# A change to a kernel

A Trainium2 kernel in raw Bass. Each change is traced through the code before it is run; then its result is given, and at the end why.

## The inputs

From the reference program:

~~~python
kernel_name = 'mk_xattn_seq_d1_seqx_r2_d9de99'
~~~

The reference program's inputs, by name, type and shape:

~~~text
x: float32 [16, 512, 1024]
ctx_2048: float32 [16, 512, 1024]
L0_xattn_theta_w: float32 [256, 512]
L0_xattn_theta_b: float32 [256]
L0_xattn_phi_w: float32 [256, 512]
L0_xattn_phi_b: float32 [256]
L0_xattn_g_w: float32 [256, 512]
L0_xattn_g_b: float32 [256]
L0_xattn_w_w: float32 [512, 256]
L0_xattn_w_b: float32 [512]
L0_xattn_bn_gamma: float32 [512]
L0_xattn_bn_beta: float32 [512]
L0_xattn_bn_mean: float32 [512]
L0_xattn_bn_var: float32 [512]
~~~

## The kernel

This version passes the check below.

~~~python
from contextlib import ExitStack
import concourse.bass as bass
from concourse import mybir
F32 = mybir.dt.float32
F32R = mybir.dt.float32r
BF16 = mybir.dt.bfloat16
ALU = mybir.AluOpType
ACT = mybir.ActivationFunctionType
P = 128
EPS = 1e-5
def xattn_kernel(nc, x, ctx_in, theta_w, theta_b, phi_w, phi_b, g_w, g_b, w_w, w_b,
                 bn_gamma, bn_beta, bn_mean, bn_var, out):
    B, C, N = x.shape
    CI = theta_w.shape[0]
    KC = C // P
    KI = CI // P
    HALF = 512
    NH = N // HALF
    CH = N // P
    QT = 4
    QN = N // QT
    NK = C // 32
    RING = 4
    assert CH * 32 == QN and NH * HALF == N
    HELD = [(0, 0), (0, 1), (0, 2), (1, 1), (1, 2), (1, 3), (2, 2), (2, 3), (3, 0), (3, 3)]
    UPPER = len(HELD) * P
    BANK_SPAN = [(0, 3 * P), (3 * P, 6 * P), (6 * P, UPPER)]
    LOWER = [(3, 2), (0, 3), (1, 0), (2, 1), (3, 1), (2, 0)]
    TURNED_EARLY = [(0, 0, 0), (1, 1, 0), (2, 2, 0), (3, 1, 1), (4, 2, 1), (6, 2, 2), (8, 0, 3)]
    TURNED_LATE = [(5, 3, 1), (7, 3, 2), (9, 3, 3)]
    LAST_OF_BANK = (2, 5, 9)
    PLAIN = [(0, 3, 0), (3, 6, 5), (6, 9, 10), (9, 10, 15)]
    T_BANK = [0, 1, 2, 0]
    Q_BANK = [1, 2]
    T_ORDER = [2, 3, 1, 0]
    NW = 5
    NO = KC * NH
    NT = KI * NH
    with ExitStack() as ctx:
        def sb(name, shape, dt=F32):
            return ctx.enter_context(nc.sbuf_tensor(name, shape, dt))
        def sem(name):
            return ctx.enter_context(nc.semaphore(name))
        x_sb = [sb(f"x_sb{p}", [P, KC, N]) for p in range(2)]
        ctx_sb = sb("ctx_sb", [P, NK, QN])
        ctxT = sb("ctxT", [P, RING, C])
        ctxT_hi = sb("ctxT_hi", [P, CH, C], F32R)
        ctxT_lo = sb("ctxT_lo", [P, CH, C], F32R)
        x_hi = sb("x_hi", [P, KC, N], F32R)
        x_lo = sb("x_lo", [P, KC, N], F32R)
        th_hi = sb("th_hi", [P, KI, N], F32R)
        th_lo = sb("th_lo", [P, KI, N], F32R)
        gram_hi = sb("gram_hi", [P, UPPER], F32R)
        gram_lo = sb("gram_lo", [P, UPPER], F32R)
        low_hi = sb("low_hi", [P, len(LOWER), P], F32R)
        low_lo = sb("low_lo", [P, len(LOWER), P], F32R)
        stage = sb("stage", [P, UPPER])
        mt = sb("mt", [P, KC, C], F32R)
        q_hi = sb("q_hi", [P, KI, C], F32R)
        q_lo = sb("q_lo", [P, KI, C], F32R)
        wt_hi = sb("wt_hi", [P, KC, CI], F32R)
        wt_lo = sb("wt_lo", [P, KC, CI], F32R)
        wp_hi = sb("wp_hi", [P, KC, CI], F32R)
        wp_lo = sb("wp_lo", [P, KC, CI], F32R)
        z_hi = sb("z_hi", [P, KC, C], F32R)
        z_lo = sb("z_lo", [P, KC, C], F32R)
        phi_nat = sb("phi_nat", [P, KI, C])
        zb_row = sb("zb_row", [P, C])
        bp_row = sb("bp_row", [P, CI])
        ctx_sum = sb("ctx_sum", [P, C])
        sum_hi = sb("sum_hi", [P, C], F32R)
        sum_lo = sb("sum_lo", [P, C], F32R)
        ident = sb("ident", [P, P])
        ident_r = sb("ident_r", [P, P], F32R)
        ones_r = sb("ones_r", [P, P], F32R)
        junk = sb("junk", [P, KI, C], BF16)
        s_col = sb("s_col", [P, KC])
        p1_raw = sb("p1_raw", [P, KI])
        p1 = sb("p1", [P, KI])
        vec_rows = sb("vec_rows", [5 * KC + 3 * KI, P])
        vec_cols = sb("vec_cols", [P, 5 * KC + 3 * KI])
        bt_col, bp_col, bg_col = (vec_cols[:, 5 * KC + i * KI:5 * KC + (i + 1) * KI] for i in range(3))
        nbp_col = sb("nbp_col", [P, KI])
        tmp = sb("tmp", [P, 8, KC])
        const = sb("const", [P, KC])
        scale = sb("scale", [P, KC])
        m_flat = mt[:, :, :].rearrange("p a b -> p (a b)")
        t_hi = mt[:, 0:2, :].rearrange("p a (b c) -> p (a b) c", b=2)
        t_lo = mt[:, 2:4, :].rearrange("p a (b c) -> p (a b) c", b=2)
        g_nat = x_sb[1][:, 0, :].rearrange("p (k c) -> p k c", k=KI)
        w_nat = x_sb[1][:, 1, :].rearrange("p (m c) -> p m c", m=KC)
        wsT = x_sb[1][:, 1, :].rearrange("p (k o) -> p k o", k=KI)
        first_half = x_sb[1][:, 2:4, :].rearrange("p a (b c) -> p (a b) c", b=2)
        theta_nat = stage[:, 0:KI * C].rearrange("p (k c) -> p k c", k=KI)
        bg_wide = zb_row[:, 0:KI * P].rearrange("p (k c) -> p k c", k=KI)
        VECTORS = (w_b, bn_gamma, bn_beta, bn_mean, bn_var, theta_b, phi_b, g_b)
        def load_first_ctx(eng, parts, half):
            src = ctx_in[0].rearrange("(k q) (a n) -> a q k n", q=32, a=QT)
            cols = slice(half * (QN // 2), (half + 1) * (QN // 2))
            for a in parts:
                eng.dma_start(ctx_sb[32 * a:32 * a + 32, :, cols], src[a][:, :, cols]).then_inc(in_first[half], 16)
        def load_vectors(eng, which):
            for i in which:
                v = VECTORS[i]
                row = sum(u.shape[0] // P for u in VECTORS[:i])
                eng.dma_start(vec_rows[row:row + v.shape[0] // P, :],
                              v.rearrange("(m p) -> m p", p=P)).then_inc(in_vec, 16)
        def turned_ctx(b, c):
            return first_half[:, c - RING, :] if first(b) and c >= RING else ctxT[:, c % RING, :]
        gbank = [ctx.enter_context(nc.psum_tensor(f"gbank{i}", [P, HALF], F32)) for i in range(3)]
        wbank = [ctx.enter_context(nc.psum_tensor(f"wbank{i}", [P, HALF], F32)) for i in range(NW)]
        M_BANK = [wbank[4], wbank[0], wbank[4], wbank[0]]
        FIRST_M_BANK = [wbank[4], wbank[0], wbank[1], wbank[2]]
        W_BANK = [wbank[3], wbank[4]]
        TP_BANK = [wbank[0], wbank[1], wbank[2], wbank[3]]
        S_BANK = wbank[3]
        Z_BANK = [wbank[4], wbank[0], wbank[1], wbank[2]]
        ZB_BANK = wbank[3]
        LOW_BANK = [wbank[4], wbank[0]]
        TH_BANK = [[wbank[1], wbank[2]], [wbank[4], wbank[0]]]
        OUT_BANK = [[wbank[1], wbank[2]], [wbank[3], gbank[0]], [wbank[4], wbank[0]], [wbank[1], wbank[2]]]
        in_w1, in_w2, in_w3, in_vec, in_bp = (sem(n) for n in ("in_w1", "in_w2", "in_w3", "in_vec", "in_bp"))
        in_w4 = sem("in_w4")
        in_ctx = sem("in_ctx")
        in_x = [sem(f"in_x{p}") for p in range(2)]
        stored = sem("stored")
        ident_done, ones_done, ident_r_made = sem("ident_done"), sem("ones_done"), sem("ident_r_made")
        vec_step = sem("vec_step")
        vec_turned = sem("vec_turned")
        root_done, scale_made = sem("root_done"), sem("scale_made")
        zb_done, zb_taken = sem("zb_done"), sem("zb_taken")
        in_first = [sem(f"in_first{h}") for h in range(2)]
        first_lo = sem("first_lo")
        first_x_lo, first_x_lo_pool = sem("first_x_lo"), sem("first_x_lo_pool")
        w_scaled, wide_made = sem("w_scaled"), sem("wide_made")
        w_turned, w_taken = sem("w_turned"), sem("w_taken")
        tp_turned, tp_hi_made, tp_taken = sem("tp_turned"), sem("tp_hi_made"), sem("tp_taken")
        z_done, z_hi_made, z_taken = sem("z_done"), sem("z_hi_made"), sem("z_taken")
        ctxT_made = sem("ctxT_made")
        ctxT_hi_made = sem("ctxT_hi_made")
        ctxT_lo_made = sem("ctxT_lo_made")
        ctxT_used = sem("ctxT_used")
        sum_split = sem("sum_split")
        x_hi_made, x_lo_made = sem("x_hi_made"), sem("x_lo_made")
        gram_chunk = sem("gram_chunk")
        gram_row = sem("gram_row")
        m_done, m_made = sem("m_done"), sem("m_made")
        gram_f32 = sem("gram_f32")
        gram_hi_made, gram_lo_made = sem("gram_hi_made"), sem("gram_lo_made")
        low_done, low_hi_made, low_lo_made = (sem(n) for n in ("low_done", "low_hi_made", "low_lo_made"))
        s_done, s_made, s_taken = (sem(n) for n in ("s_done", "s_made", "s_taken"))
        th_done, th_hi_made, th_lo_made = (sem(n) for n in ("th_done", "th_hi_made", "th_lo_made"))
        t_done, t_taken, t_hi_made, t_lo_made = (sem(n) for n in ("t_done", "t_taken", "t_hi_made", "t_lo_made"))
        q_done, q_taken, q_hi_made, q_lo_made = (sem(n) for n in ("q_done", "q_taken", "q_hi_made", "q_lo_made"))
        work_free = sem("work_free")
        out_done = sem("out_done")
        def f(ap):
            return ap.bitcast(F32)
        def held(tile, j, i):
            at = HELD.index((j, i)) * P
            return tile[:, at:at + P]
        def gram_block(up, low, j, i):
            return held(up, j, i) if (j, i) in HELD else low[:, LOWER.index((j, i)), :]
        def gram_bank(place):
            i = min(place // 3, 2)
            at = place * P - BANK_SPAN[i][0]
            return gbank[i][:, at:at + P]
        def first(b):
            return isinstance(b, int) and b == 0
        def batches(eng, body):
            body(0, 0, 0, True, True)
            body(1, 0, 1, True, True)
            with eng.Fori(1, B // 2 - 1) as t:
                body(2 * t, t, 0, True, True)
                body(2 * t + 1, t, 1, True, True)
            body(B - 2, B // 2 - 1, 0, True, False)
            body(B - 1, B // 2 - 1, 1, False, False)
        block = ctx.enter_context(nc.Block())
        @block.sync
        def _(sp):
            def load_ctx(b):
                src = ctx_in[b].rearrange("(k q) (a n) -> a q k n", q=32, a=QT)
                for a in range(QT):
                    sp.dma_start(ctx_sb[32 * a:32 * a + 32, :, :], src[a]).then_inc(in_ctx, 16)
            def load_x(b, par):
                sp.dma_start(x_sb[par][:, :, :], x[b].rearrange("(m p) n -> p m n", p=P)).then_inc(in_x[par], 16)
            load_first_ctx(sp, (0, 1), 0)
            load_vectors(sp, range(0, 4))
            load_first_ctx(sp, (0, 1), 1)
            sp.dma_start(w_nat, w_w.rearrange("(m p) c -> p m c", p=P)).then_inc(in_w1, 16)
            sp.dma_start(theta_nat, theta_w.rearrange("(k p) c -> p k c", p=P)).then_inc(in_w4, 16)
            sp.dma_start(phi_nat[:, :, :], phi_w.rearrange("(k p) c -> p k c", p=P)).then_inc(in_w3, 16)
            load_x(0, 0)
            sp.dma_start(g_nat, g_w.rearrange("(k p) c -> p k c", p=P)).then_inc(in_w2, 16)
            sp.dma_start(bp_row[:, :], phi_b.partition_broadcast(P)).then_inc(in_bp, 16)
            sp.wait_ge(ctxT_made, CH)
            load_ctx(1)
            sp.wait_ge(zb_done, 1)
            sp.wait_ge(first_lo, CH)
            sp.wait_ge(ctxT_used, CH)
            load_x(1, 1)
            def body(b, half, par, nxt, nxt2):
                if nxt2:
                    sp.wait_ge(ctxT_made, CH * b + 2 * CH)
                    load_ctx(b + 2)
                for m in range(KC):
                    sp.wait_ge(work_free, NO * b + NH * (m + 1))
                    sp.dma_start(out[b].rearrange("(m p) n -> m p n", p=P)[m], x_sb[par][:, m, :]).then_inc(stored, 16)
                if nxt2:
                    sp.wait_ge(stored, b * (16 * KC) + 16 * KC)
                    load_x(b + 2, par)
            batches(sp, body)
            sp.wait_ge(stored, 16 * KC * B)
        @block.gpsimd
        def _(pool):
            nc.gpsimd.memset(ident[:, :], 0.0).then_inc(ident_done, 1)
            pool.wait_ge(ident_done, 1)
            nc.gpsimd.affine_select(out=ident[:, :], in_=ident[:, :], compare_op=ALU.not_equal, fill=1.0, base=0,
                                    pattern=[[-1, P]], channel_multiplier=1).then_inc(ident_done, 1)
            nc.gpsimd.memset(ones_r[:, :].bitcast(F32), 1.0).then_inc(ones_done, 1)
            def lo_part(b, c, sem_):
                nc.gpsimd.tensor_tensor(ctxT_lo[:, c, :], turned_ctx(b, c), f(ctxT_hi[:, c, :]),
                                        ALU.subtract).then_inc(sem_, 1)
            def sum_up(b, c):
                src = turned_ctx(b, c)
                if c == 0:
                    nc.gpsimd.tensor_copy(ctx_sum[:, :], src).then_inc(ctxT_used, 1)
                else:
                    pool.wait_ge(ctxT_used, CH * b + c)
                    if c == CH - 1:
                        nc.gpsimd.tensor_tensor(sum_hi[:, :], ctx_sum[:, :], src, ALU.add).then_inc(sum_split, 1)
                    nc.gpsimd.tensor_tensor(ctx_sum[:, :], ctx_sum[:, :], src, ALU.add).then_inc(ctxT_used, 1)
            def sum_rest(b):
                pool.wait_ge(ctxT_used, CH * b + CH)
                pool.wait_ge(sum_split, 2 * b + 1)
                nc.gpsimd.tensor_tensor(sum_lo[:, :], ctx_sum[:, :], f(sum_hi[:, :]), ALU.subtract).then_inc(sum_split, 1)
            def prep_ctx(b):
                pool.wait_ge(sum_split, 2 * b)
                for c in range(CH):
                    pool.wait_ge(ctxT_hi_made, CH * b + (c + 1))
                    lo_part(b, c, ctxT_lo_made)
                    sum_up(b, c)
                sum_rest(b)
            def prep_x(b, par):
                for k in range(KC):
                    pool.wait_ge(x_hi_made, KC * b + (k + 1))
                    nc.gpsimd.tensor_tensor(x_lo[:, k, :], x_sb[par][:, k, :], f(x_hi[:, k, :]),
                                            ALU.subtract).then_inc(x_lo_made, 1)
            for c in range(CH):
                pool.wait_ge(ctxT_hi_made, c + 1)
                lo_part(0, c, first_lo)
            for c in range(CH):
                sum_up(0, c)
            sum_rest(0)
            for k in (2, 3):
                pool.wait_ge(x_hi_made, k + 1)
                nc.gpsimd.tensor_tensor(x_lo[:, k, :], x_sb[0][:, k, :], f(x_hi[:, k, :]),
                                        ALU.subtract).then_inc(first_x_lo_pool, 1)
            def body(b, half, par, nxt, nxt2):
                if nxt:
                    prep_ctx(b + 1)
                    prep_x(b + 1, 1 - par)
            batches(pool, body)
        @block.scalar
        def _(act):
            def hi(dst, src, sem_):
                nc.scalar.activation(dst, src, ACT.Copy).then_inc(sem_, 1)
            def ctx_hi(b, c):
                act.wait_ge(ctxT_made, CH * b + (c + 1))
                hi(ctxT_hi[:, c, :], turned_ctx(b, c), ctxT_hi_made)
            def prep_x(b, half, par):
                act.wait_ge(in_x[par], 16 * half + 16)
                for k in range(KC):
                    hi(x_hi[:, k, :], x_sb[par][:, k, :], x_hi_made)
            load_first_ctx(act, (2, 3), 0)
            load_vectors(act, range(4, 8))
            load_first_ctx(act, (2, 3), 1)
            act.wait_ge(ident_done, 2)
            nc.scalar.activation(tmp[:, 7, :], ident[:, 0:KC], ACT.Sqrt)
            hi(ident_r[:, :], ident[:, :], ident_r_made)
            for c in range(CH):
                ctx_hi(0, c)
                if c == 1:
                    act.wait_ge(vec_step, 2)
                    nc.scalar.activation(tmp[:, 1, :], tmp[:, 0, :], ACT.Sqrt).then_inc(root_done, 1)
            act.wait_ge(scale_made, 1)
            act.wait_ge(in_w1, 16)
            for m in range(KC):
                nc.scalar.activation(w_nat[:, m, :], w_nat[:, m, :], ACT.Identity,
                                     scale=scale[:, m:m + 1]).then_inc(w_scaled, 1)
            def first_x_hi(k):
                hi(x_hi[:, k, :], x_sb[0][:, k, :], x_hi_made)
            def first_gram_hi(i):
                a, z = BANK_SPAN[i]
                act.wait_ge(gram_f32, i + 1)
                hi(gram_hi[:, a:z], stage[:, a:z], gram_hi_made)
            def z_hi_part(j):
                act.wait_ge(z_done, j + 1)
                hi(z_hi[:, j, :], Z_BANK[j][:, :], z_hi_made)
            for i in range(KC):
                act.wait_ge(m_done, min(i + 1, KC - 1))
                if i == KC - 1:
                    act.wait_ge(gram_chunk, CH)
                hi(mt[:, i, :], FIRST_M_BANK[i][:, :], m_made)
            for g, dst in enumerate((wt_hi[:, 0:2, :], wt_hi[:, 2:4, :], wp_hi[:, 0:2, :], wp_hi[:, 2:4, :])):
                act.wait_ge(tp_turned, g + 1)
                hi(dst, TP_BANK[g][:, :].rearrange("p (k c) -> p k c", k=2), tp_hi_made)
            act.wait_ge(in_x[0], 16)
            first_x_hi(0)
            first_gram_hi(0)
            first_gram_hi(1)
            z_hi_part(0)
            first_gram_hi(2)
            first_x_hi(1)
            z_hi_part(1)
            first_x_hi(2)
            z_hi_part(2)
            first_x_hi(3)
            z_hi_part(3)
            def body(b, half, par, nxt, nxt2):
                def next_hi(c):
                    if nxt:
                        act.wait_ge(gram_chunk, CH * b + (c + 1))
                        ctx_hi(b + 1, c)
                def m_rows():
                    for i in range(KC):
                        if i < KC - 1:
                            act.wait_ge(m_done, (KC - 1) * b + (i + 1))
                        else:
                            next_hi(0)
                            act.wait_ge(gram_chunk, CH * b + CH)
                        hi(mt[:, i, :], M_BANK[i][:, :], m_made)
                def gram_hi_parts():
                    for i, (a, z) in enumerate(BANK_SPAN):
                        act.wait_ge(gram_f32, 3 * b + (i + 1))
                        hi(gram_hi[:, a:z], stage[:, a:z], gram_hi_made)
                if not first(b):
                    m_rows()
                    next_hi(1)
                    gram_hi_parts()
                    next_hi(2)
                for g in range(2):
                    act.wait_ge(low_done, 2 * b + (g + 1))
                    hi(low_hi[:, 3 * g:3 * g + 3, :],
                       LOW_BANK[g][:, 0:3 * P].rearrange("p (j c) -> p j c", j=3), low_hi_made)
                if first(b):
                    next_hi(0)
                    next_hi(1)
                    next_hi(2)
                def theta(m):
                    for h in range(NH):
                        act.wait_ge(th_done, NT * b + (NH * m + h + 1))
                        nc.scalar.activation(th_hi[:, m, h * HALF:(h + 1) * HALF], TH_BANK[m][h][:, :],
                                             ACT.Identity, bias=bt_col[:, m:m + 1]).then_inc(th_hi_made, 1)
                next_hi(3)
                theta(0)
                next_hi(4)
                next_hi(5)
                for r, m in enumerate(T_ORDER):
                    act.wait_ge(t_taken, KC * b + (r + 1))
                    hi(t_hi[:, m, :], stage[:, r * CI:(r + 1) * CI], t_hi_made)
                next_hi(6)
                next_hi(7)
                for k in range(KI):
                    act.wait_ge(q_taken, KI * b + (k + 1))
                    hi(q_hi[:, k, :], stage[:, k * C:(k + 1) * C], q_hi_made)
                theta(1)
                if nxt:
                    prep_x(b + 1, half + (1 if par else 0), 1 - par)
            batches(act, body)
        @block.vector
        def _(dve):
            steps = [0]
            def chain(ins):
                steps[0] += 1
                ins.then_inc(vec_step, 1)
                dve.wait_ge(vec_step, steps[0])
            def transpose_chunk(b, c):
                if not first(b):
                    if isinstance(b, int) and b == 1 and c < RING:
                        dve.wait_ge(ctxT_used, c + 1)
                    else:
                        dve.wait_ge(ctxT_used, CH * b + (c + 1 - RING))
                nc.vector.transpose(turned_ctx(b, c).rearrange("p (k q) -> p k q", q=32),
                                    ctx_sb[:, :, 32 * c:32 * c + 32]).then_inc(ctxT_made, 1)
            wb_, gamma_, beta_, mean_, var_ = (vec_cols[:, i * KC:(i + 1) * KC] for i in range(5))
            ve, root, r0, r2, r3, r4, wm = (tmp[:, i, :] for i in range(7))
            dve.wait_ge(in_first[0], 16 * QT)
            transpose_chunk(0, 0)
            dve.wait_ge(vec_turned, 1)
            chain(nc.vector.tensor_copy(vec_cols[:, :], wbank[3][:, 0:5 * KC + 3 * KI]))
            chain(nc.vector.tensor_scalar(ve, var_, EPS, None, ALU.add))
            transpose_chunk(0, 1)
            transpose_chunk(0, 2)
            dve.wait_ge(root_done, 1)
            chain(nc.vector.reciprocal(r0, root))
            transpose_chunk(0, 3)
            chain(nc.vector.tensor_tensor(r2, r0, r0, ALU.mult))
            dve.wait_ge(in_first[1], 16 * QT)
            transpose_chunk(0, 4)
            chain(nc.vector.tensor_tensor(r3, r2, ve, ALU.mult))
            transpose_chunk(0, 5)
            chain(nc.vector.tensor_scalar(r4, r3, -0.5, 1.5, ALU.mult, ALU.add))
            transpose_chunk(0, 6)
            chain(nc.vector.tensor_tensor(r2, r0, r4, ALU.mult))
            transpose_chunk(0, 7)
            chain(nc.vector.tensor_tensor(r0, r2, gamma_, ALU.mult))
            nc.vector.tensor_scalar(scale[:, :], r0, 1.0 / N, None, ALU.mult).then_inc(scale_made, 1)
            chain(nc.vector.tensor_tensor(wm, wb_, mean_, ALU.subtract))
            chain(nc.vector.tensor_tensor(r3, wm, r0, ALU.mult))
            chain(nc.vector.tensor_tensor(const[:, :], r3, beta_, ALU.add))
            chain(nc.vector.tensor_scalar(nbp_col[:, :], bp_col[:, :], float(N), None, ALU.mult))
            dve.wait_ge(ones_done, 1)
            for k in range(KI):
                nc.vector.tensor_scalar(bg_wide[:, k, :], f(ones_r[:, :]), bg_col[:, k:k + 1], None,
                                        ALU.mult).then_inc(wide_made, 1)
            def gram_sum(b, i):
                a, z, m = PLAIN[i]
                g = min(i, 2)
                if i < 3:
                    dve.wait_ge(gram_row, 3 * b + (i + 1))
                at = a * P - BANK_SPAN[g][0]
                ins = nc.vector.tensor_tensor(stage[:, a * P:z * P], gbank[g][:, at:at + (z - a) * P],
                                              f(m_flat[:, m * P:(m + z - a) * P]), ALU.add)
                if i != 2:
                    ins.then_inc(gram_f32, 1)
            def gram_lo_part(b, i):
                a, z = BANK_SPAN[i]
                dve.wait_ge(gram_hi_made, 3 * b + (i + 1))
                nc.vector.tensor_tensor(gram_lo[:, a:z], stage[:, a:z], f(gram_hi[:, a:z]),
                                        ALU.subtract).then_inc(gram_lo_made, 1)
            def first_x_lo_part(k):
                dve.wait_ge(x_hi_made, k + 1)
                nc.vector.tensor_tensor(x_lo[:, k, :], x_sb[0][:, k, :], f(x_hi[:, k, :]),
                                        ALU.subtract).then_inc(first_x_lo, 1)
            def z_lo_part(j):
                dve.wait_ge(z_hi_made, j + 1)
                nc.vector.tensor_tensor(z_lo[:, j, :], Z_BANK[j][:, :], f(z_hi[:, j, :]),
                                        ALU.subtract).then_inc(z_taken, 1)
            dve.wait_ge(w_turned, KI)
            for k in range(KI):
                nc.vector.tensor_copy(wsT[:, k, :], W_BANK[k][:, :]).then_inc(w_taken, 1)
            for g, (dh, dl) in enumerate(((wt_hi[:, 0:2, :], wt_lo[:, 0:2, :]), (wt_hi[:, 2:4, :], wt_lo[:, 2:4, :]),
                                          (wp_hi[:, 0:2, :], wp_lo[:, 0:2, :]), (wp_hi[:, 2:4, :], wp_lo[:, 2:4, :]))):
                dve.wait_ge(tp_hi_made, g + 1)
                nc.vector.tensor_tensor(dl, TP_BANK[g][:, :].rearrange("p (k c) -> p k c", k=2), f(dh),
                                        ALU.subtract).then_inc(tp_taken, 1)
            for i in range(len(PLAIN)):
                gram_sum(0, i)
            z_lo_part(0)
            gram_lo_part(0, 0)
            first_x_lo_part(0)
            z_lo_part(1)
            gram_lo_part(0, 1)
            first_x_lo_part(1)
            z_lo_part(2)
            gram_lo_part(0, 2)
            z_lo_part(3)
            dve.wait_ge(zb_done, 1)
            nc.vector.tensor_copy(zb_row[:, :], ZB_BANK[:, :]).then_inc(zb_taken, 1)
            def body(b, half, par, nxt, nxt2):
                def next_ctx():
                    dve.wait_ge(in_ctx, b * (16 * QT) + 16 * QT)
                    for c in range(RING):
                        transpose_chunk(b + 1, c)
                if not first(b):
                    if nxt:
                        next_ctx()
                    for i in range(len(PLAIN)):
                        gram_sum(b, i)
                    for i in range(len(BANK_SPAN)):
                        gram_lo_part(b, i)
                for g in range(2):
                    dve.wait_ge(low_hi_made, 2 * b + (g + 1))
                    nc.vector.tensor_tensor(low_lo[:, 3 * g:3 * g + 3, :],
                                            LOW_BANK[g][:, 0:3 * P].rearrange("p (j c) -> p j c", j=3),
                                            f(low_hi[:, 3 * g:3 * g + 3, :]),
                                            ALU.subtract).then_inc(low_lo_made, 1)
                def theta(m):
                    for h in range(NH):
                        dve.wait_ge(th_hi_made, NT * b + (NH * m + h + 1))
                        cols = slice(h * HALF, (h + 1) * HALF)
                        nc.vector.scalar_tensor_tensor(out=th_lo[:, m, cols], in0=TH_BANK[m][h][:, :],
                                                       scalar=bt_col[:, m:m + 1], in1=f(th_hi[:, m, cols]),
                                                       op0=ALU.add, op1=ALU.subtract).then_inc(th_lo_made, 1)
                def columns_of_s():
                    dve.wait_ge(s_done, b + 1)
                    for i in range(KC):
                        nc.vector.tensor_tensor_reduce(junk[:, 0, i * P:(i + 1) * P], S_BANK[:, i * P:(i + 1) * P], ident[:, :], 1.0, 0.0,
                                                       ALU.mult, ALU.add, s_col[:, i:i + 1]).then_inc(s_made, 1)
                if first(b):
                    next_ctx()
                    dve.wait_ge(in_bp, 16)
                else:
                    columns_of_s()
                theta(0)
                if nxt:
                    transpose_chunk(b + 1, 4)
                    transpose_chunk(b + 1, 5)
                if first(b):
                    columns_of_s()
                dve.wait_ge(s_made, 6 * b + KC)
                def t_lo_part(r):
                    m = T_ORDER[r]
                    dve.wait_ge(t_hi_made, KC * b + (r + 1))
                    nc.vector.tensor_tensor(t_lo[:, m, :], stage[:, r * CI:(r + 1) * CI], f(t_hi[:, m, :]),
                                            ALU.subtract).then_inc(t_lo_made, 1)
                for r, m in enumerate(T_ORDER):
                    dve.wait_ge(t_done, KC * b + (r + 1))
                    nc.vector.scalar_tensor_tensor(out=stage[:, r * CI:(r + 1) * CI], in0=bp_row[:, :],
                                                   scalar=s_col[:, m:m + 1],
                                                   in1=gbank[T_BANK[r]][:, 0:CI],
                                                   op0=ALU.mult, op1=ALU.add).then_inc(t_taken, 1)
                    if r > 0:
                        t_lo_part(r - 1)
                t_lo_part(KC - 1)
                for k in range(KI):
                    nc.vector.tensor_tensor_reduce(junk[:, k, :], S_BANK[:, :], phi_nat[:, k, :], 1.0, 0.0,
                                                   ALU.mult, ALU.add, p1_raw[:, k:k + 1]).then_inc(s_made, 1)
                dve.wait_ge(s_made, 6 * b + 6)
                nc.vector.tensor_tensor(p1[:, :], p1_raw[:, :], nbp_col[:, :], ALU.add).then_inc(s_taken, 1)
                if nxt:
                    transpose_chunk(b + 1, 6)
                    transpose_chunk(b + 1, 7)
                def q_lo_part(k):
                    dve.wait_ge(q_hi_made, KI * b + (k + 1))
                    nc.vector.tensor_tensor(q_lo[:, k, :], stage[:, k * C:(k + 1) * C], f(q_hi[:, k, :]),
                                            ALU.subtract).then_inc(q_lo_made, 1)
                dve.wait_ge(s_taken, b + 1)
                for k in range(KI):
                    dve.wait_ge(q_done, KI * b + (k + 1))
                    nc.vector.scalar_tensor_tensor(out=stage[:, k * C:(k + 1) * C], in0=zb_row[:, :],
                                                   scalar=p1[:, k:k + 1], in1=gbank[Q_BANK[k]][:, :],
                                                   op0=ALU.mult, op1=ALU.add).then_inc(q_taken, 1)
                    if k > 0:
                        q_lo_part(k - 1)
                q_lo_part(KI - 1)
                theta(1)
                for m in range(KC):
                    for h in range(NH):
                        cols = slice(h * HALF, (h + 1) * HALF)
                        dve.wait_ge(out_done, NO * b + (NH * m + h + 1))
                        nc.vector.scalar_tensor_tensor(out=x_sb[par][:, m, cols], in0=OUT_BANK[m][h][:, :],
                                                       scalar=const[:, m:m + 1], in1=x_sb[par][:, m, cols],
                                                       op0=ALU.add, op1=ALU.add).then_inc(work_free, 1)
            batches(dve, body)
        @block.tensor
        def _(pe):
            def mm(dst, lhsT, rhs, start, stop):
                return nc.tensor.matmul(dst, lhsT, rhs, start=start, stop=stop, skip_group_check=True)
            def turn_vectors():
                pe.wait_ge(ident_done, 2)
                pe.wait_ge(in_vec, 16 * 8)
                rows = 5 * KC + 3 * KI
                nc.tensor.transpose(wbank[3][:, 0:rows], vec_rows[:, :], ident[0:rows, 0:rows]).then_inc(vec_turned, 1)
            def turn_theta_phi():
                for g in range(4):
                    name, nat = ((in_w4, theta_nat), (in_w3, phi_nat))[g // 2]
                    pe.wait_ge(name, 16)
                    if g < 3:
                        pe.wait_ge(m_made, 2 + g)
                    else:
                        pe.wait_ge(w_taken, 1)
                    for j in range(2):
                        for k in range(KI):
                            c = 2 * (g % 2) + j
                            ins = nc.tensor.transpose(TP_BANK[g][:, j * CI + k * P:j * CI + (k + 1) * P],
                                                      nat[:, k, c * P:(c + 1) * P], ident[:, :])
                    ins.then_inc(tp_turned, 1)
            def turn_w():
                pe.wait_ge(w_scaled, KC)
                for k in range(KI):
                    if k == 0:
                        pe.wait_ge(vec_step, 1)
                    else:
                        pe.wait_ge(m_made, 1)
                    for m in range(KC):
                        ins = nc.tensor.transpose(W_BANK[k][:, m * P:(m + 1) * P], w_nat[:, m, k * P:(k + 1) * P],
                                                  ident[:, :])
                    ins.then_inc(w_turned, 1)
            def make_z():
                pe.wait_ge(in_w2, 16)
                pe.wait_ge(w_taken, 2)
                for j in range(KC):
                    if j > 0:
                        pe.wait_ge(tp_taken, j)
                    for k in range(KI):
                        ins = nc.tensor.matmul(Z_BANK[j][:, :], g_nat[:, k, j * P:(j + 1) * P], wsT[:, k, :],
                                               start=k == 0, stop=k == KI - 1)
                    ins.then_inc(z_done, 1)
                pe.wait_ge(tp_taken, 4)
                pe.wait_ge(wide_made, KI)
                for k in range(KI):
                    ins = nc.tensor.matmul(ZB_BANK[:, :], bg_wide[:, k, :], wsT[:, k, :], start=k == 0,
                                           stop=k == KI - 1)
                ins.then_inc(zb_done, 1)
            turn_vectors()
            pe.wait_ge(ident_r_made, 1)
            def body(b, half, par, nxt, nxt2):
                def hi_of(c, i):
                    return ctxT_hi[:, c, i * P:(i + 1) * P]
                def s_chunk(c):
                    pe.wait_ge(ctxT_hi_made, CH * b + (c + 1))
                    mm(gbank[0][:, 0:3 * P], hi_of(c, 0), ctxT_hi[:, c, 0:3 * P], c == 0, False)
                    mm(gbank[1][:, 0:3 * P], hi_of(c, 1), ctxT_hi[:, c, P:4 * P], c == 0, False)
                    mm(gbank[2][:, 0:2 * P], hi_of(c, 2), ctxT_hi[:, c, 2 * P:4 * P], c == 0, False)
                    mm(gbank[2][:, 2 * P:4 * P], hi_of(c, 3),
                       ctxT_hi[:, c, :].rearrange("p (k q) -> p k q", q=P)[:, 0::3, :], False, False)
                if first(b):
                    for c in range(CH):
                        s_chunk(c)
                        pe.wait_ge(first_lo, c + 1)
                        for i in range(KC):
                            ins = mm(FIRST_M_BANK[i][:, :], hi_of(c, i), ctxT_lo[:, c, :], c == 0, c == CH - 1)
                            if i == KC - 1:
                                ins.then_inc(gram_chunk, 1)
                            elif c == CH - 1:
                                ins.then_inc(m_done, 1)
                else:
                    pe.wait_ge(work_free, NO * b + (4 - NO))
                    for c in range(CH):
                        s_chunk(c)
                    for i in range(KC):
                        if i < 2:
                            pe.wait_ge(work_free, NO * b + ((5, 6)[i] - NO))
                        else:
                            pe.wait_ge(m_made, KC * b + (i - 1))
                        for c in range(CH):
                            if i == 0:
                                pe.wait_ge(ctxT_lo_made, CH * b + (c + 1 - CH))
                            ins = mm(M_BANK[i][:, :], hi_of(c, i), ctxT_lo[:, c, :], c == 0, c == CH - 1)
                            if i == KC - 1:
                                ins.then_inc(gram_chunk, 1)
                        if i < KC - 1:
                            ins.then_inc(m_done, 1)
                def column_sums():
                    pe.wait_ge(sum_split, 2 * b + 2)
                    mm(S_BANK[:, :], ones_r[:, :], sum_hi[:, :], True, False)
                    mm(S_BANK[:, :], ones_r[:, :], sum_lo[:, :], False, True).then_inc(s_done, 1)
                if first(b):
                    turn_w()
                    turn_theta_phi()
                else:
                    pe.wait_ge(work_free, NO * b + (3 - NO))
                    column_sums()
                def turned(blocks):
                    for place, j, i in blocks:
                        ins = mm(gram_bank(place), mt[:, j, i * P:(i + 1) * P], ident_r[:, :], False,
                                 place in LAST_OF_BANK)
                        if place in LAST_OF_BANK:
                            ins.then_inc(gram_row, 1)
                pe.wait_ge(m_made, KC * b + 3)
                turned(TURNED_EARLY)
                pe.wait_ge(m_made, KC * b + 4)
                turned(TURNED_LATE)
                def theta(m, ks):
                    for k in ks:
                        if k == 0 and m == 0 and first(b):
                            pe.wait_ge(tp_taken, 4)
                            pe.wait_ge(z_taken, 4)
                        elif k == 0 and m == 0:
                            pe.wait_ge(work_free, NO * b)
                        if k == 0 and m == 1:
                            pe.wait_ge(low_lo_made, 2 * b + 2)
                        if m == 0 and first(b) and k < 2:
                            pe.wait_ge(first_x_lo, k + 1)
                        elif m == 0 and first(b):
                            pe.wait_ge(first_x_lo_pool, k - 1)
                        elif m == 0:
                            pe.wait_ge(x_lo_made, KC * b + (k + 1 - KC))
                        w_h, w_l = wt_hi[:, k, m * P:(m + 1) * P], wt_lo[:, k, m * P:(m + 1) * P]
                        for w, src in ((w_h, x_hi), (w_h, x_lo), (w_l, x_hi)):
                            for h in range(NH):
                                last = k == KC - 1 and w is w_l
                                ins = mm(TH_BANK[m][h][:, :], w, src[:, k, h * HALF:(h + 1) * HALF],
                                         k == 0 and src is x_hi and w is w_h, last)
                                if last:
                                    ins.then_inc(th_done, 1)
                def t_block(r):
                    m = T_ORDER[r]
                    dst = gbank[T_BANK[r]][:, 0:CI]
                    for j in range(KC):
                        g_h, g_l = gram_block(gram_hi, low_hi, j, m), gram_block(gram_lo, low_lo, j, m)
                        mm(dst, g_h, wp_hi[:, j, :], j == 0, False)
                        mm(dst, g_h, wp_lo[:, j, :], False, False)
                        ins = mm(dst, g_l, wp_hi[:, j, :], False, j == KC - 1)
                    ins.then_inc(t_done, 1)
                if first(b):
                    make_z()
                theta(0, (0, 1))
                if first(b):
                    pe.wait_ge(z_taken, 2)
                pe.wait_ge(gram_f32, 3 * b + 3)
                for g in range(2):
                    for n in range(3):
                        j, i = LOWER[3 * g + n]
                        ins = nc.tensor.transpose(LOW_BANK[g][:, n * P:(n + 1) * P], held(stage, i, j), ident[:, :])
                    ins.then_inc(low_done, 1)
                theta(0, (2, 3))
                if first(b):
                    pe.wait_ge(zb_taken, 1)
                    column_sums()
                pe.wait_ge(gram_lo_made, 3 * b + 3)
                pe.wait_ge(low_lo_made, 2 * b + 1)
                t_block(0)
                t_block(1)
                pe.wait_ge(low_lo_made, 2 * b + 2)
                t_block(2)
                pe.wait_ge(t_taken, KC * b + 1)
                t_block(3)
                theta(1, (0, 1))
                pe.wait_ge(t_taken, KC * b + 3)
                for r, j in enumerate(T_ORDER):
                    pe.wait_ge(t_lo_made, KC * b + (r + 1))
                    for k in range(KI):
                        dst = gbank[Q_BANK[k]][:, :]
                        t_h, t_l = t_hi[:, j, k * P:(k + 1) * P], t_lo[:, j, k * P:(k + 1) * P]
                        mm(dst, t_h, z_hi[:, j, :], r == 0, False)
                        mm(dst, t_h, z_lo[:, j, :], False, False)
                        ins = mm(dst, t_l, z_hi[:, j, :], False, r == KC - 1)
                        if r == KC - 1:
                            ins.then_inc(q_done, 1)
                theta(1, (2, 3))
                def out_part(m, k):
                    q_h, q_l = q_hi[:, k, m * P:(m + 1) * P], q_lo[:, k, m * P:(m + 1) * P]
                    for w, src in ((q_h, th_hi), (q_h, th_lo), (q_l, th_hi)):
                        for h in range(NH):
                            last = k == KI - 1 and w is q_l
                            ins = mm(OUT_BANK[m][h][:, :], w, src[:, k, h * HALF:(h + 1) * HALF],
                                     k == 0 and src is th_hi and w is q_h, last)
                            if last:
                                ins.then_inc(out_done, 1)
                pe.wait_ge(q_lo_made, KI * b + 1)
                pe.wait_ge(th_lo_made, NT * b + NH)
                pe.wait_ge(s_taken, b + 1)
                pe.wait_ge(t_taken, KC * b + 4)
                out_part(0, 0)
                out_part(1, 0)
                pe.wait_ge(q_lo_made, KI * b + 2)
                pe.wait_ge(th_lo_made, NT * b + NT)
                out_part(0, 1)
                out_part(1, 1)
                for m in (2, 3):
                    if m == 3:
                        pe.wait_ge(work_free, NO * b + NH)
                    out_part(m, 0)
                    out_part(m, 1)
            batches(pe, body)
_INS = ['x', 'ctx_2048', 'L0_xattn_theta_w', 'L0_xattn_theta_b', 'L0_xattn_phi_w', 'L0_xattn_phi_b',
        'L0_xattn_g_w', 'L0_xattn_g_b', 'L0_xattn_w_w', 'L0_xattn_w_b', 'L0_xattn_bn_gamma',
        'L0_xattn_bn_beta', 'L0_xattn_bn_mean', 'L0_xattn_bn_var']
_OUT = ((16, 512, 1024), 'float32')
def kernel(**inputs):
    import numpy as _np
    import concourse.bacc as _bacc
    from concourse import mybir as _mybir
    from concourse.bass_utils import run_bass_kernel_spmd as _run
    nc = _bacc.Bacc("TRN2", target_bir_lowering=False, num_devices=1, dynamic_dma_scratch_size=1024)
    arrays, args = {}, []
    for name in _INS:
        a = _np.ascontiguousarray(inputs[name])
        arrays[f"in_{name}_dram"] = a
        args.append(nc.dram_tensor(f"in_{name}_dram", a.shape, _mybir.dt.from_np(a.dtype), kind="ExternalInput").ap())
    shape, dtype = _OUT
    args.append(nc.dram_tensor("out_0_dram", shape, _mybir.dt.from_np(_np.dtype(dtype)), kind="ExternalOutput").ap())
    xattn_kernel(nc, *args)
    r = _run(nc, [arrays], core_ids=[0])
    return r.results[0]["out_0_dram"]
~~~

## The check

Each version is built for the chip and then run in the instruction-level simulator with its race detector on. The run must end, and the outputs must be finite and agree with the reference within bounds. A version can fail by a data race, a semaphore race, a deadlock, NaN or inf, wrong values, a read of memory that it has not written, or a refusal by the build. The simulator fills memory that was never written with NaN and refuses most reads of bytes that still belong to an earlier tile. The race detector takes semaphore waits and drains, with what follows from them, as order. Queue order serves between TensorE's matmuls and transposes, except in the row-tile case below; on another engine it does not order a compute instruction's write after an earlier compute instruction's read, whatever the distance. It also counts as data races, when nothing orders them, two engines on one PSUM bank and 32-partition quadrant, reads included; two matmuls from different row tiles of one tiling mode into one bank and quadrant; and two Pool instructions in which different Q7 cores both read or both write the same 16 partitions, the cores being counted from each operand's start partition. A wait on an engine's compute instruction covers its earlier compute instructions. Most reads of SBUF or PSUM bytes last written under another tensor's name are refused, padding included.

## Change 1, to the kernel above

~~~diff
--- before.py
+++ after.py
@@ -118,6 +118,7 @@
         ZB_BANK = wbank[3]
         LOW_BANK = [wbank[4], wbank[0]]
         TH_BANK = [[wbank[1], wbank[2]], [wbank[4], wbank[0]]]
+        LAST_PIECES = [(0, HALF, wbank[1]), (HALF, HALF // 2, wbank[2]), (HALF + HALF // 2, HALF // 2, wbank[3])]
         OUT_BANK = [[wbank[1], wbank[2]], [wbank[3], gbank[0]], [wbank[4], wbank[0]], [wbank[1], wbank[2]]]
         in_w1, in_w2, in_w3, in_vec, in_bp = (sem(n) for n in ("in_w1", "in_w2", "in_w3", "in_vec", "in_bp"))
         in_w4 = sem("in_w4")
@@ -203,14 +204,20 @@
                 if nxt2:
                     sp.wait_ge(ctxT_made, CH * b + 2 * CH)
                     load_ctx(b + 2)
-                for m in range(KC):
+                for m in range(KC if nxt else KC - 1):
                     sp.wait_ge(work_free, NO * b + NH * (m + 1))
                     sp.dma_start(out[b].rearrange("(m p) n -> m p n", p=P)[m], x_sb[par][:, m, :]).then_inc(stored, 16)
+                if not nxt:
+                    m = KC - 1
+                    for i, (a, n, bank) in enumerate(LAST_PIECES):
+                        sp.wait_ge(work_free, NO * b + (NH * m + i + 1))
+                        sp.dma_start(out[b].rearrange("(m p) n -> p m n", p=P)[:, m, a:a + n],
+                                     x_sb[par][:, m, a:a + n]).then_inc(stored, 16)
                 if nxt2:
                     sp.wait_ge(stored, b * (16 * KC) + 16 * KC)
                     load_x(b + 2, par)
             batches(sp, body)
-            sp.wait_ge(stored, 16 * KC * B)
+            sp.wait_ge(stored, 16 * (KC * B - 1 + len(LAST_PIECES)))
         @block.gpsimd
         def _(pool):
             nc.gpsimd.memset(ident[:, :], 0.0).then_inc(ident_done, 1)
@@ -536,7 +543,16 @@
                         q_lo_part(k - 1)
                 q_lo_part(KI - 1)
                 theta(1)
+                def last_row(m):
+                    for i, (a, n, bank) in enumerate(LAST_PIECES):
+                        dve.wait_ge(out_done, NO * b + (NH * m + i + 1))
+                        nc.vector.scalar_tensor_tensor(out=x_sb[par][:, m, a:a + n], in0=bank[:, 0:n],
+                                                       scalar=const[:, m:m + 1], in1=x_sb[par][:, m, a:a + n],
+                                                       op0=ALU.add, op1=ALU.add).then_inc(work_free, 1)
                 for m in range(KC):
+                    if m == KC - 1 and not nxt:
+                        last_row(m)
+                        break
                     for h in range(NH):
                         cols = slice(h * HALF, (h + 1) * HALF)
                         dve.wait_ge(out_done, NO * b + (NH * m + h + 1))
@@ -730,6 +746,14 @@
                                      k == 0 and src is th_hi and w is q_h, last)
                             if last:
                                 ins.then_inc(out_done, 1)
+                def last_row(m):
+                    for a, n, bank in LAST_PIECES:
+                        for k in range(KI):
+                            q_h, q_l = q_hi[:, k, m * P:(m + 1) * P], q_lo[:, k, m * P:(m + 1) * P]
+                            mm(bank[:, 0:n], q_h, th_hi[:, k, a:a + n], k == 0, False)
+                            mm(bank[:, 0:n], q_h, th_lo[:, k, a:a + n], False, False)
+                            ins = mm(bank[:, 0:n], q_l, th_hi[:, k, a:a + n], False, k == KI - 1)
+                        ins.then_inc(out_done, 1)
                 pe.wait_ge(q_lo_made, KI * b + 1)
                 pe.wait_ge(th_lo_made, NT * b + NH)
                 pe.wait_ge(s_taken, b + 1)
@@ -743,8 +767,11 @@
                 for m in (2, 3):
                     if m == 3:
                         pe.wait_ge(work_free, NO * b + NH)
-                    out_part(m, 0)
-                    out_part(m, 1)
+                    if m == KC - 1 and not nxt:
+                        last_row(m)
+                    else:
+                        out_part(m, 0)
+                        out_part(m, 1)
             batches(pe, body)
 _INS = ['x', 'ctx_2048', 'L0_xattn_theta_w', 'L0_xattn_theta_b', 'L0_xattn_phi_w', 'L0_xattn_phi_b',
         'L0_xattn_g_w', 'L0_xattn_g_b', 'L0_xattn_w_w', 'L0_xattn_w_b', 'L0_xattn_bn_gamma',
~~~

### Trace

1. The hunks, in order.
 - Constants: `LAST_PIECES` is added, giving (0, 512, wbank[1]), (512, 256, wbank[2]) and (768, 256, wbank[3]).
 - sync: for `not nxt`, the row m = 3 is stored in three column pieces, using `work_free` and `stored`. The final `stored` wait becomes 16 * (KC*B - 1 + 3).
 - vector: a `last_row` reads the three banks, updates `x_sb[par]`, waits on `out_done` and increments `work_free`. A `break` ends the m loop.
 - tensor, definition: a `last_row` makes six matmuls per piece (KI = 2, three products) into `bank[:, 0:n]`, with one `out_done` per piece.
 - tensor, call: at m = 3 with `not nxt`, `last_row(m)` replaces the two `out_part` calls.

2. Which trips are changed? `batches` passes `nxt` as False only in `body(B - 1, B // 2 - 1, 1, False, False)`. With `_OUT` batch 16 that is b = 15, par = 1. For b = 0, 1, the loop trips and b = 14, `KC if nxt else KC - 1` is 4, the `if not nxt` blocks are skipped and the tensor branch takes the `else`. Those trips are unaltered. In the last trip b is a Python integer, so NO * b = 8 * 15 = 120.

3. Counts on `out_done`. Before b = 15 it stands at 120, eight per batch. In b = 15 the rows m = 0, 1, 2 give 121 to 126. The last row gives 127, 128, 129. The vector side waits `NO * b + (NH * m + i + 1)` = 120 + 6 + i + 1 = 127, 128, 129. These match piece by piece, and no later batch relies on a total of 128. Only TensorE increments this semaphore, and its matmuls complete in program order, as the Trainium skill's page "TensorE: Matmul & The Clock Gate" states, so each count names one piece.

4. Counts on `work_free`. Rows 0 to 2 of b = 15 give 121 to 126, the pieces 127 to 129. Sync waits 122, 124, 126 for the first three stores, then 127, 128, 129. Only VectorE increments it. A store of piece i reads `x_sb[1][:, 3, a:a+n]` after the instruction that wrote exactly those columns. The column ranges 0–511, 512–767 and 768–1023 tile the row without overlap. Closed by `sp.wait_ge(work_free, NO * b + (NH * m + i + 1))`.

5. Counts on `stored`. Batches 0 to 14 make 60 stores, b = 15 makes 3 + 3 = 6, in all 66. The new final wait is 16 * (64 - 1 + 3) = 1056 = 16 * 66. The intermediate waits sit under `nxt2`, which is False in b = 14 and 15, so they count only earlier stores. Neither a hang nor an early end comes from this.

6. Operand legality. `out[b].rearrange("(m p) n -> p m n", p=P)[:, m, a:a + n]` is a [128, n] view matching `x_sb[par][:, m, a:a + n]`. `bank[:, 0:n]` is [128, 512] or [128, 256] fp32, inside one 2 KiB bank. The matmul operands are F32R slices as in `out_part`. The vector instruction takes one tensor from PSUM, one from SBUF and a [P, 1] scalar. Nothing is read unwritten: `th_hi`, `th_lo`, `q_hi` and `q_lo` are covered by the earlier waits `q_lo_made, KI * b + 2` and `th_lo_made, NT * b + NT`.

7. Accumulation. Each piece starts with `k == 0` on its first matmul and ends with `k == KI - 1`. The pieces lie in three different banks, so no `start` clears another piece's bits. Each piece finishes before the next begins. Values are right if the banks are free.

8. Are the banks free? The only wait before the last row on TensorE is `pe.wait_ge(work_free, NO * b + NH)`, that is 122. Vector's increments map as follows: 121 is m = 0, h = 0, reading `OUT_BANK[0][0]` = wbank[1]; 122 is m = 0, h = 1, reading wbank[2]; 123 is m = 1, h = 0, reading `OUT_BANK[1][0]` = wbank[3]; 124 reads gbank[0]; 125 and 126 read wbank[4] and wbank[0]. Pieces 0 and 1 write wbank[1] and wbank[2], whose readers are 121 and 122. Those two are closed by the wait for 122.

9. Piece 2 writes wbank[3] with `mm(bank[:, 0:n], q_h, th_hi[:, k, a:a + n], k == 0, False)`. The last earlier user of that bank is row m = 1, half 0: `out_part(1, 0)` and `out_part(1, 1)` wrote it, and the vector instruction `in0=OUT_BANK[m][h][:, :]` reads it, ending with increment 123. Does a wait for 123 come before piece 2 on TensorE? Inside `last_row` there is no wait at all. Between the wait for 122 and piece 2 there are only matmuls of pieces 0 and 1.

10. Could another chain order them? TensorE's waits after `out_part(1, 1)` are only the one for 122. Its earlier waits (`s_taken`, `t_taken`, `q_lo_made`, `th_lo_made`) are met by vector instructions that stand before the output loop in vector order, so they cannot cover the read of 123. In the other direction, vector waits 123 on `out_done` for its read, which orders that read after TensorE's row 1, not before row 3. The read at 123 and the write by piece 2 are therefore unordered.

11. Would spacing in time save it? Pieces 0 and 1 take twelve matmuls, so the vector read of wbank[3] may well end earlier in simulated time. That distance is no semaphore wait, and the detector takes only waits and what follows from them as order between two engines. The pair is TensorE write against VectorE read at the same bytes, columns 0–255 of wbank[3], all four quadrants. The Trainium skill's PSUM page gives the rule that accesses by two engines must be semaphore-guarded by bank and quadrant.

12. Remaining places. The vector reads of the pieces against TensorE writes: 127 to 129 cover pieces 0 to 2, and no matmul follows. Reading wbank[1] while TensorE writes wbank[2] is a different bank. Within b = 15 the in-place update of `x_sb[par]` follows no store of the same columns. No cycle of waits exists: TensorE's last wait, 122, needs only row 0.

13. Weighing. Counts, shapes, stores and accumulation hold. The third piece takes wbank[3], still possibly being read for row 1, half 0, under a wait that reaches only 122 where 123 would cover that read. The missing order exists on every schedule, and no build refusal or hang precedes it. The forecast is a data race on wbank[3] in the last batch.

Verdict before the run: it fails with a data race (chance of passing: 4 in 100).

### Result

The version failed with a data race.

~~~text
PsumBankConflict: PSUM bank conflict (core 0): PE WRITE(wbank3) and the earlier DVE READ(wbank3) both use PSUM bank 6, partitions 0-31, and nothing orders them: the earlier instruction is DVE instruction #887 and engine PE is only synchronized with DVE instructions through #886.
Prior Instruction I-1905 : DVE TensorScalarPtr wait:S[out_done]>=123 out=[dt.float32@x_sb1_set+1024:[[4096, 128], [1, 512]]] in=[dt.float32@wbank3_set:[[512, 128], [1, 512]], dt.float32@const_set+1:[[4, 128], [1, 1]], dt.float32@x_sb1_set+1024:[[4096, 128], [1, 512]]] op0=AluOpType.add reverse0=False op1=AluOpType.add reverse1=False apply_transpose=False is_tensor_scalar_addr=False is_scalar_tensor_tensor=True is_tensor_tensor_scan=False negate_second_output=False  update:S[work_free]++1
Current Instruction I-3890 :  PE Matmult out=[dt.float32@wbank3_set:[[512, 128], [1, 256]]] in=[dt.float32r@th_hi_set+768:[[2048, 128], [1, 256]], dt.float32r@q_hi_set+384:[[1024, 128], [1, 128]]] start_tensor_calc=True stop_tensor_calc=False tile_size=(128, 128) tile_position=(0, 0) 
~~~

## Trying a fix

Step 9 found this. PE I-3890 is piece 2's first matmul (`th_hi_set+768`, `q_hi_set+384`); DVE #887, waiting `out_done` 123, is row 1, half 0, and #886 is increment 122. TensorE needs `work_free` 123 before that piece alone, so pieces 0 and 1 keep their wait.

~~~diff
--- before.py
+++ after.py
@@ -749,4 +749,6 @@
                 def last_row(m):
                     for a, n, bank in LAST_PIECES:
+                        if bank is wbank[3]:
+                            pe.wait_ge(work_free, NO * b + NH + 1)
                         for k in range(KI):
                             q_h, q_l = q_hi[:, k, m * P:(m + 1) * P], q_lo[:, k, m * P:(m + 1) * P]
~~~

The wait for 123 puts DVE #887's read of wbank[3] before piece 2's writes. It cannot deadlock: that read needs only `out_done` 123, which row 1's matmuls, already issued, supply. Pieces 0 and 1 are covered by 122. The piece counts 127 to 129 and the 66 stores stay as traced. The small remaining risk is a second fault in the split stores that the first stop hid. Chance of passing: 95 in 100.

The patched version passed the check.

The run confirms that the wait for 123 orders piece 2 after VectorE's read, and the check found no second fault; the patched version was not run on a chip. It cures the fault and keeps all three pieces. It gives up the chance for piece 2 to start while that read is still pending. Raising the wait ahead of row 3 to 123 would also order it, but would hold pieces 0 and 1 too.

## Why change 1 failed

The deciding rule, from the Trainium skill's PSUM page, is that two engines on one bank and quadrant need a semaphore between them. Before the change, row 3 used `wbank[1]` and `wbank[2]`, which the wait for 122 frees, and the next batch reused `wbank[3]` after `pe.wait_ge(work_free, NO * b + (3 - NO))`. On a chip an overlap raises `PSUM_COLLISION` and spoils data; whether these two accesses overlap there was not run.

The trace in hindsight. The forecast of a data race was right. Steps 8 and 9 decided it by mapping each `work_free` count to the bank whose read it ends. Step 10 rightly rules out another chain.

The message bears out step 11: the twelve matmuls in between do not count as order. The recount of steps 3 to 5 holds: 127 to 129 on both `out_done` and `work_free`, and 66 stores, or 1056. The patched version passed with those counts unchanged.

To carry over. When a write is moved to another PSUM bank, find each other engine's latest earlier access to that bank and quadrant, and check that a semaphore wait, direct or through other waits, orders the writer after it. The count that freed the former banks need not cover that access.
